# Staggered refill of the four LSTM gate banks: a separate window phase per bank, shifted input-projection blocks, and revised filler pacing

A Trainium2 kernel in Tile, reviewed for correctness before it was run.

## The reference

~~~python
import numpy as np
import jax
import jax.numpy as jnp
def _softmax(x, axis=-1):
    return jax.nn.softmax(x, axis=axis)
def _gelu(x):
    return jax.nn.gelu(x, approximate=True)
def _silu(x):
    return jax.nn.silu(x)
def _sigmoid(x):
    return jax.nn.sigmoid(x)
def _layernorm(x, axis=-1, eps=1e-05):
    m = jnp.mean(x, axis=axis, keepdims=True)
    v = jnp.var(x, axis=axis, keepdims=True)
    return (x - m) / jnp.sqrt(v + eps)
def _scatter_add(tgt, idx, src, axis=0):
    return tgt.at[idx].add(src)
def _segment_sum(src, seg, n):
    return jax.ops.segment_sum(src, seg, n)
kernel_name = 'mk_cond_resid_d2_seqx_r4_da0455'
def setup_inputs(seed: int=0):
    np.random.seed(seed)
    _w = jnp.asarray
    def _rec_inputs():
        import jax
        import jax.numpy as jnp
        _rk = jax.random.key(seed)
        x = -0.000125 + 0.9999 * jax.random.normal(jax.random.fold_in(_rk, 1), (2, 1024, 256), jnp.float32)
        _lenS = 1024 - jax.random.randint(jax.random.fold_in(_rk, 7), (2,), 0, max(1, 1024 // 4) + 1, jnp.int32)
        _lenS2 = 1024 - jax.random.randint(jax.random.fold_in(_rk, 8), (2,), 0, max(1, 1024 // 4) + 1, jnp.int32)
        cond_1024 = -0.00493535 + 1.00056 * jax.random.normal(jax.random.fold_in(_rk, 11), (2, 256), jnp.float32)
        return (x, cond_1024)
    x, cond_1024 = _rec_inputs()
    def _L0_cond_setup():
        import jax, jax.numpy as jnp
        import numpy as np
        import math
        N, T, D, H = (64, 128, 256, 256)
        key = jax.random.key(seed)
        k1, k2, k3, k4 = jax.random.split(key, 4)
        x = jax.random.normal(k1, (N, T, D), dtype=jnp.float32)
        h0 = jax.random.normal(k2, (N, H), dtype=jnp.float32)
        Wx = jax.random.normal(k3, (D, 4 * H), dtype=jnp.float32) / math.sqrt(D)
        Wh = jax.random.normal(k4, (H, 4 * H), dtype=jnp.float32) / math.sqrt(H)
        b = jnp.zeros((4 * H,), dtype=jnp.float32)
        return {'x': x, 'h0': h0, 'Wx': Wx, 'Wh': Wh, 'b': b}
    _L0_cond_all = _L0_cond_setup()
    _L0_cond_in = {k: v for k, v in _L0_cond_all.items() if k in ('Wx', 'Wh', 'b')}
    del _L0_cond_all
    def _L1_cond_setup():
        import jax, jax.numpy as jnp
        import numpy as np
        D_MODEL = 256
        D_FF = 1024
        N_EXPERTS = 8
        TOP_K = 2
        N_SHARED = 2
        B, T = (4, 512)
        key = jax.random.key(seed)
        ks = jax.random.split(key, 9)
        Hs = D_FF // 2
        Hr = D_FF // 4
        inp = {'x': jax.random.normal(ks[0], (B, T, D_MODEL), dtype=jnp.float32), 't_emb': jax.random.normal(ks[1], (B, D_MODEL), dtype=jnp.float32), 'W_router': 0.01 * jax.random.normal(ks[2], (N_EXPERTS, 2 * D_MODEL), dtype=jnp.float32), 'router_bias': jnp.zeros((N_EXPERTS,), dtype=jnp.float32), 's_w1': 0.02 * jax.random.normal(ks[3], (N_SHARED, Hs, D_MODEL), dtype=jnp.float32), 's_w3': 0.02 * jax.random.normal(ks[4], (N_SHARED, Hs, D_MODEL), dtype=jnp.float32), 's_w2': 0.02 * jax.random.normal(ks[5], (N_SHARED, D_MODEL, Hs), dtype=jnp.float32), 'r_w1': 0.02 * jax.random.normal(ks[6], (N_EXPERTS, Hr, D_MODEL), dtype=jnp.float32), 'r_w2': 0.02 * jax.random.normal(ks[7], (N_EXPERTS, D_MODEL, Hr), dtype=jnp.float32)}
        return inp
    _L1_cond_all = _L1_cond_setup()
    _L1_cond_in = {k: v for k, v in _L1_cond_all.items() if k in ('W_router', 'router_bias', 's_w1', 's_w3', 's_w2', 'r_w1', 'r_w2')}
    del _L1_cond_all
    return {'x': x, 'cond_1024': cond_1024, 'L0_cond_Wx': _L0_cond_in['Wx'], 'L0_cond_Wh': _L0_cond_in['Wh'], 'L0_cond_b': _L0_cond_in['b'], 'L1_cond_W_router': _L1_cond_in['W_router'], 'L1_cond_router_bias': _L1_cond_in['router_bias'], 'L1_cond_s_w1': _L1_cond_in['s_w1'], 'L1_cond_s_w3': _L1_cond_in['s_w3'], 'L1_cond_s_w2': _L1_cond_in['s_w2'], 'L1_cond_r_w1': _L1_cond_in['r_w1'], 'L1_cond_r_w2': _L1_cond_in['r_w2']}
def reference(x, cond_1024, L0_cond_Wx, L0_cond_Wh, L0_cond_b, L1_cond_W_router, L1_cond_router_bias, L1_cond_s_w1, L1_cond_s_w3, L1_cond_s_w2, L1_cond_r_w1, L1_cond_r_w2):
    import jax
    import jax.numpy as jnp
    def _L0_cond_ref(x, h0, Wx, Wh, b):
        import jax, jax.numpy as jnp
        import numpy as np
        import math
        N, T, D, H = (64, 128, 256, 256)
        Hdim = h0.shape[1]
        c0 = jnp.zeros_like(h0)
        xW = jnp.einsum('ntd,dk->tnk', x, Wx) + b
        def step(carry, xw_t):
            prev_h, prev_c = carry
            a = xw_t + prev_h @ Wh
            i = jax.nn.sigmoid(a[:, :Hdim])
            f = jax.nn.sigmoid(a[:, Hdim:2 * Hdim])
            o = jax.nn.sigmoid(a[:, 2 * Hdim:3 * Hdim])
            g = jnp.tanh(a[:, 3 * Hdim:])
            next_c = f * prev_c + i * g
            next_h = o * jnp.tanh(next_c)
            return ((next_h, next_c), next_h)
        _, hs = jax.lax.scan(step, (h0, c0), xW)
        return jnp.transpose(hs, (1, 0, 2))
    def _L1_cond_ref(x, t_emb, W_router, router_bias, s_w1, s_w3, s_w2, r_w1, r_w2):
        import jax, jax.numpy as jnp
        import numpy as np
        D_MODEL = 256
        D_FF = 1024
        N_EXPERTS = 8
        TOP_K = 2
        N_SHARED = 2
        B, T = (4, 512)
        Bn, Tn, C = x.shape
        N = Bn * Tn
        x_flat = x.reshape(N, C)
        t_flat = jnp.broadcast_to(t_emb[:, None, :], (Bn, Tn, C)).reshape(N, C)
        shared_out = jnp.zeros_like(x_flat)
        for e in range(N_SHARED):
            h = jax.nn.silu(x_flat @ s_w1[e].T) * (x_flat @ s_w3[e].T)
            shared_out = shared_out + h @ s_w2[e].T
        shared_out = shared_out / N_SHARED
        router_in = jnp.concatenate([x_flat, t_flat], axis=-1)
        s = jax.nn.sigmoid((router_in @ W_router.T).astype(jnp.float32))
        sel_scores = s + router_bias
        _, topk_idx = jax.lax.top_k(sel_scores, TOP_K)
        s_sel = jnp.take_along_axis(s, topk_idx, axis=1)
        denom = jnp.sum(s_sel, axis=1, keepdims=True)
        gates = jnp.where(denom > 1e-09, s_sel / (denom + 1e-09), 1.0 / TOP_K).astype(x.dtype)
        gates_full = jnp.sum(jax.nn.one_hot(topk_idx, N_EXPERTS, dtype=x.dtype) * gates[..., None], axis=1)
        routed_out = jnp.zeros_like(x_flat)
        for e in range(N_EXPERTS):
            h = jax.nn.gelu(x_flat @ r_w1[e].T, approximate=False)
            routed_out = routed_out + h @ r_w2[e].T * gates_full[:, e:e + 1]
        out = (shared_out + routed_out) / (N_SHARED + TOP_K)
        return out.reshape(Bn, Tn, C)
    x = x + _L0_cond_ref(x, cond_1024, L0_cond_Wx, L0_cond_Wh, L0_cond_b)
    x = x + _L1_cond_ref(x, cond_1024, L1_cond_W_router, L1_cond_router_bias, L1_cond_s_w1, L1_cond_s_w3, L1_cond_s_w2, L1_cond_r_w1, L1_cond_r_w2)
    return x
_drawn_inputs = setup_inputs
def setup_inputs(seed=0):
    import zlib
    import numpy as np
    out = dict(_drawn_inputs(seed))
    spreads = {'L0_cond_b': (0.0, 0.1), 'L1_cond_router_bias': (0.0, 0.737)}
    factors = {'cond_1024': 8.0,
     'L1_cond_W_router': 8.0,
     'L1_cond_s_w1': 8.0,
     'L1_cond_s_w3': 8.0,
     'L1_cond_s_w2': 8.0,
     'L1_cond_r_w1': 5.933,
     'L1_cond_r_w2': 5.759}
    for name, (base, spread) in spreads.items():
        noise = np.random.default_rng([zlib.crc32(name.encode()), seed]).standard_normal(out[name].shape)
        drawn = base * np.exp(spread * noise) if base else spread * noise
        out[name] = jnp.asarray(drawn.astype(out[name].dtype))
    for name, factor in factors.items():
        out[name] = (out[name] * factor).astype(out[name].dtype)
    return out
~~~

## The kernel before

This version passed the check below.

~~~python
from collections import deque
from contextlib import ExitStack
import concourse.bass as bass
import concourse.tile as tile
from concourse import mybir
from concourse.masks import make_identity
from concourse._compat import with_exitstack
F32 = mybir.dt.float32
BF16 = mybir.dt.bfloat16
AF = mybir.ActivationFunctionType
ALU = mybir.AluOpType
AX = mybir.AxisListType
PSUM = bass.MemoryType.PSUM
P = 128
N = 2
T = 1024
D = 256
K = D // P
Q = 4
ROWS = P // Q
TB = ROWS // N
XB = 128
LOAD = 2
E = 8
HR = 256
NS = 2
HS = 512
TOP_K = 2
LAST = 32
GROUPS = [128] * 3 + [32] + [128] * 3 + [64] * 3 + [LAST]
PACES = [128] * 6 + [60, 60, 48, 27, 0]
FILL_BANKS = 2
ROOM = 4
ASIDE = 0.19
WARM = 5
FETCH = 256
EARLY = 12
STEP = 137
FROM, UPTO = 72, 140
WAITS = (
    0, 1, 12, 13, 14, 15, 15, 16, 17, 18, 19, 20, 21, 22, 23, 24, 25, 26, 27, 28, 29,
    30, 31, 31, 32, 33, 34, 35, 36, 37, 38, 39, 40, 41, 42, 43, 44, 45, 46, 47, 47,
    48, 49, 50, 51, 52, 53, 54, 55, 56, 57, 58, 59, 60, 61, 62, 63, 63, 64, 65, 66,
    67, 68, 69, 70, 71, 72, 73, 74, 75, 76, 77, 78, 79, 79, 80, 81, 82, 83, 84, 85,
    86, 87, 88, 89, 90, 91, 92, 93, 94, 95, 95, 96, 97, 98, 99, 100, 101, 102, 103,
    104, 105, 106, 107, 108, 109, 110, 111, 111, 112, 113, 114, 115, 116, 117, 118,
    119, 120, 121, 122, 123, 124, 125, 126, 127, 127, 128, 129, 130, 131, 132, 133,
    134, 135, 136, 137, 138, 139, 140, 141, 142, 143, 143, 144, 145, 146, 147, 148,
    149, 149, 150, 151, 152, 153, 154, 155, 156, 157, 157, 158, 159, 159, 160, 160,
    161, 162, 163, 164, 165, 165, 166, 167, 168, 169, 170, 171, 172, 173, 174, 175,
    175, 176, 177, 178, 179, 180, 181, 181, 182, 183, 184, 185, 185, 186, 187, 188,
    189, 189, 190, 191, 191, 192, 193, 193, 194, 195, 196, 197, 197, 198, 199, 200,
    201, 201, 202, 203, 204, 205, 206, 207, 207, 208, 209, 210, 211, 212, 213, 214,
    215, 216, 217, 218, 218, 219, 220, 221, 222, 223, 223, 224, 225, 226, 227, 228,
    229, 230, 231, 232, 233, 234, 235, 236, 237, 238, 239, 239, 240, 241, 242, 243,
    244, 245, 246, 247, 248, 249, 250, 251, 252, 253, 254, 255, 255, 256, 257, 258,
    259, 260, 261, 262, 263, 264, 265, 266, 267, 268, 269, 270, 271, 271, 272, 273,
    274, 275, 276, 277, 278, 279, 280, 281, 282, 283, 284, 285, 286, 287, 287, 288,
    289, 290, 291, 292, 293, 294, 295, 296, 297, 298, 299, 300, 301, 302, 303, 303,
    304, 305, 306, 307, 308, 309, 310, 311, 312, 313, 314, 315, 316, 317, 318, 319,
    319, 320, 321, 322, 323, 324, 325, 326, 327, 328, 329, 330, 331, 332, 333, 334,
    335, 335, 336, 337, 338, 339, 340, 341, 342, 343, 344, 345, 346, 347, 348, 349,
    350, 351, 351, 352, 353, 354, 355, 356, 357, 358, 359, 360, 361, 362, 363, 364,
    365, 366, 367, 367, 368, 369, 370, 371, 372, 373, 374, 375, 376, 377, 378, 379,
    380, 381, 382, 383, 383, 384, 385, 386, 387, 388, 389, 390, 391, 392, 393, 394,
    395, 396, 397, 398, 399, 399, 400, 401, 402, 403, 404, 405, 406, 407, 408, 409,
    410, 411, 412, 413, 414, 415, 415, 416, 417, 418, 419, 419, 420, 421, 421, 422,
    423, 423, 424, 425, 425, 427, 428, 430, 431, 431, 432, 433, 433, 434, 435, 435,
    436, 437, 437, 438, 439, 439, 440, 441, 444, 447, 447, 448, 449, 450, 451, 452,
    453, 454, 455, 456, 457, 460, 462, 463, 463, 464, 465, 466, 467, 468, 469, 470,
    471, 472, 473, 474, 475, 476, 479, 479, 480, 481, 482, 483, 484, 485, 486, 487,
    488, 489, 490, 491, 492, 493, 494, 495, 495, 496, 497, 498, 499, 500, 501, 502,
    503, 504, 505, 506, 507, 508, 509, 510, 511, 511, 512, 513, 514, 515, 516, 517,
    518, 519, 520, 521, 521, 522, 523, 526, 527, 527, 528, 529, 529, 530, 531, 532,
    533, 534, 535, 536, 537, 538, 539, 540, 541, 542, 543, 543, 544, 545, 546, 547,
    548, 549, 550, 551, 552, 553, 554, 555, 556, 557, 558, 559, 559, 560, 561, 562,
    563, 564, 565, 566, 567, 568, 569, 570, 571, 572, 573, 574, 575, 575, 576, 577,
    578, 579, 580, 581, 582, 583, 584, 585, 586, 587, 588, 589, 590, 591, 591, 592,
    593, 594, 595, 596, 597, 598, 599, 600, 601, 602, 603, 604, 605, 606, 607, 607,
    608, 609, 610, 611, 612, 613, 614, 615, 616, 617, 618, 619, 620, 621, 622, 623,
    623, 624, 625, 626, 627, 628, 629, 630, 631, 632, 633, 634, 635, 636, 637, 638,
    639, 639, 640, 641, 642, 643, 644, 645, 646, 647, 648, 649, 650, 651, 652, 653,
    654, 655, 655, 656, 657, 658, 659, 660, 661, 662, 663, 664, 665, 666, 667, 668,
    669, 670, 671, 671, 672, 673, 674, 675, 676, 677, 678, 679, 680, 681, 682, 683,
    684, 685, 686, 687, 687, 688, 689, 690, 691, 692, 693, 694, 695, 696, 697, 698,
    699, 700, 701, 702, 703, 703, 704, 705, 706, 707, 708, 709, 710, 711, 712, 713,
    714, 715, 716, 717, 718, 719, 719, 720, 721, 722, 723, 724, 725, 726, 727, 728,
    729, 730, 731, 732, 733, 734, 735, 735, 736, 737, 738, 739, 740, 741, 742, 743,
    744, 745, 746, 747, 748, 749, 750, 751, 751, 752, 753, 754, 755, 756, 757, 758,
    759, 760, 761, 762, 763, 764, 765, 766, 767, 767, 768, 769, 770, 771, 772, 773,
    774, 775, 776, 777, 778, 779, 780, 781, 782, 783, 783, 784, 785, 786, 787, 788,
    789, 790, 791, 792, 793, 794, 795, 796, 797, 798, 799, 799, 800, 801, 802, 803,
    804, 805, 805, 806, 807, 807, 808, 809, 810, 811, 812, 814, 815, 815, 816, 817,
    817, 818, 819, 819, 820, 821, 821, 822, 823, 823, 824, 825, 825, 826, 827, 828,
    830, 831, 831, 832, 833, 833, 834, 835, 835, 836, 837, 837, 838, 839, 840, 841,
    843, 845, 846, 847, 847, 848, 849, 850, 851, 852, 853, 854, 855, 856, 857, 858,
    859, 860, 861, 862, 862, 863, 863, 864, 865, 866, 867, 868, 869, 870, 871, 872,
    873, 874, 875, 878, 879, 879, 880, 881, 882, 883, 884, 885, 886, 887, 888, 889,
    891, 895, 895, 896, 897, 898, 899, 900, 901, 902, 903, 904, 905, 907, 910, 911,
    911, 912, 913, 914, 915, 916, 917, 918, 919, 920, 921, 922, 923, 924, 925, 926,
    927, 927, 928, 929, 930, 931, 932, 933, 934, 935, 936, 937, 938, 940, 943, 943,
    944, 945, 946, 947, 948, 949, 950, 951, 952, 953, 954, 956, 958, 959, 959, 960,
    961, 962, 963, 964, 965, 966, 967, 968, 970, 971, 972, 973, 974, 975, 975, 976,
    977, 978, 979, 980, 981, 982, 983, 984, 985, 986, 987, 988, 989, 990, 991, 991,
    992, 993, 994, 994, 997, 999, 1001, 1003, 1004, 1006, 1007, 1007, 1009, 1011,
    1017, 1019, 1020, 1021, 1022,
)
ISSUED = -188
OUT_SCALE = 1.0 / (NS + TOP_K)
RSQRT2 = 0.7071067811865476
BLOCKS = [
    (0, 0, 0), (0, 0, 1), (1, 0, 0), (1, 0, 1), (1, 1, 0), (0, 1, 0), (0, 1, 1), (1, 1, 1)
]
class Fill:
    def __init__(self):
        self.pe, self.act, self.dve = deque(), deque(), deque()
        self.aside = deque()
        self.last = False
        self.issued = ISSUED
        self.step = 0
        self.banks = FILL_BANKS
    def add(self, queue, cost, fn, lag):
        queue.append((self.step + lag, cost, fn))
    def to_act(self, cost, fn, lag=0):
        self.add(self.act, cost, fn, lag)
    def to_dve(self, cost, fn, lag=1, late=False):
        self.dve.append((self.step + lag, cost, fn, late))
    def run_dve(self, budget):
        while True:
            ready, cost, fn, late = self.dve[0] if self.dve else (0, 0.0, None, True)
            if fn and ready <= self.step and cost <= budget and not (late and self.aside):
                self.dve.popleft()
            elif self.aside and budget >= ASIDE:
                cost, fn = ASIDE, self.aside.popleft()
            else:
                return
            budget -= cost
            fn()
    def run(self, queue, budget):
        while queue and queue[0][0] <= self.step and queue[0][1] <= budget:
            _, cost, fn = queue.popleft()
            budget -= cost
            fn()
    def ready_pe(self, count, room):
        done, banks = 0, self.banks
        for opens, cost, _ in self.pe:
            if done == count or opens > banks or cost > room:
                break
            banks -= opens
            room -= cost
            done += 1
        return done
    def run_pe(self, count, room):
        done = 0
        while (
            done < count and self.pe
            and self.pe[0][0] <= self.banks and self.pe[0][1] <= room
        ):
            opens, cost, fn = self.pe.popleft()
            room -= cost
            self.banks -= opens
            fn()
            done += 1
        return done
    def let_go(self):
        self.banks += 1
@with_exitstack
def lstm_moe_kernel(
    ctx: ExitStack,
    tc: tile.TileContext,
    xT: bass.AP,
    condT: bass.AP,
    wx: bass.AP,
    wh: bass.AP,
    b: bass.AP,
    wrT: bass.AP,
    rbias: bass.AP,
    s_w1T: bass.AP,
    s_w3T: bass.AP,
    s_w2T: bass.AP,
    r_w1T: bass.AP,
    r_w2T: bass.AP,
    out: bass.AP,
):
    nc = tc.nc
    const = ctx.enter_context(tc.tile_pool(name="const", bufs=1))
    wx_sb = const.tile([P, K, 4 * D], F32, name="wx_sb")
    wh_sb = const.tile([P, K, 4 * D], F32, name="wh_sb")
    cond_sb = const.tile([P, K, N], F32, name="cond_sb")
    xT_sb = const.tile([P, K, T, N], F32, name="xT_sb")
    b_sb = const.tile([P, 4 * D // P], F32, name="b_sb")
    xT_v = xT.rearrange("(k p) t n -> p k t n", p=P)
    def load_x(t0, t1):
        for k in range(K):
            nc.sync.dma_start(out=xT_sb[:, k, t0:t1, :], in_=xT_v[:, k, t0:t1, :])
    for k in range(K):
        nc.scalar.dma_start(out=wx_sb[:, k, :], in_=wx[k * P : (k + 1) * P, :])
    load_x(0, TB)
    nc.sync.dma_start(out=b_sb, in_=b)
    nc.sync.dma_start(out=cond_sb, in_=condT.rearrange("(k p) n -> p k n", p=P))
    for k in range(K):
        nc.sync.dma_start(out=wh_sb[:, k, :], in_=wh[k * P : (k + 1) * P, :])
    load_x(TB, XB)
    wr_sb = const.tile([P, 2 * K, E], F32, name="wr_sb")
    rb_sb = const.tile([P, E], F32, name="rb_sb")
    w1_sb = const.tile([P, K, NS * HS], F32, name="w1_sb")
    w3_sb = const.tile([P, K, NS * HS], F32, name="w3_sb")
    w2_sb = const.tile([P, NS * HS // P, D], F32, name="w2_sb")
    r1_sb = const.tile([P, K, E * HR], F32, name="r1_sb")
    r2_sb = const.tile([P, E * HR // P, D], F32, name="r2_sb")
    rest = deque()
    def later(dst, src):
        rest.append((dst, src))
    def load_next():
        dst, src = rest.popleft()
        at = dst[0:1]
        while len(at.shape) > 2:
            at = at[:, 0]
        nc.vector.memset(at[:, 0:1], 0.0)
        nc.sync.dma_start(out=dst, in_=src)
    for k in range(K):
        later(xT_sb[:, k, XB : 2 * XB, :], xT_v[:, k, XB : 2 * XB, :])
    later(wr_sb, wrT.rearrange("(k p) e -> p k e", p=P))
    later(rb_sb, rbias.to_broadcast([P, E]))
    for k in range(K):
        for c in range(0, NS * HS, D):
            later(w1_sb[:, k, c : c + D], s_w1T[k * P : (k + 1) * P, c : c + D])
            later(w3_sb[:, k, c : c + D], s_w3T[k * P : (k + 1) * P, c : c + D])
    for k in range(K):
        for c in range(0, HR * E, D):
            later(r1_sb[:, k, c : c + D], r_w1T[k * P : (k + 1) * P, c : c + D])
    w2_v = s_w2T.rearrange("(c p) d -> p c d", p=P)
    r2_v = r_w2T.rearrange("(c p) d -> p c d", p=P)
    for c in range(NS * HS // P):
        later(w2_sb[:, c, :], w2_v[:, c, :])
    for c in range(E * HR // P):
        later(r2_sb[:, c, :], r2_v[:, c, :])
    for t0 in range(2 * XB, T, XB):
        for k in range(K):
            cols = slice(t0, t0 + XB)
            later(xT_sb[:, k, cols, :], xT_v[:, k, cols, :])
    SHARED = OUT_SCALE / NS
    ident = const.tile([P, P], F32, name="ident")
    make_identity(nc, ident)
    zero = const.tile([P, TB, K, N], F32, name="zero")
    nc.vector.memset(zero, 0.0)
    ident_s = const.tile([P, P], F32, name="ident_s")
    nc.vector.tensor_scalar(ident_s, ident, 1.0 / SHARED, None, ALU.mult)
    fold = const.tile([P, P // 2], F32, name="fold")
    nc.vector.tensor_add(fold, ident[:, : P // 2], ident[:, P // 2 :])
    rev = const.tile([P, E], F32, name="rev")
    nc.gpsimd.iota(
        rev,
        pattern=[[-1, E]],
        base=E,
        channel_multiplier=0,
        allow_small_or_imprecise_dtypes=True,
    )
    x2T = const.tile([P, K, T, N], F32, name="x2T")
    gates_ps = ctx.enter_context(tc.tile_pool(name="gates_ps", bufs=1, space=PSUM))
    fill_ps = ctx.enter_context(tc.tile_pool(name="fill_ps", bufs=FILL_BANKS, space=PSUM))
    cells_ps = ctx.enter_context(tc.tile_pool(name="cells_ps", bufs=1, space=PSUM))
    stepp = ctx.enter_context(tc.tile_pool(name="step", bufs=3))
    inputs = ctx.enter_context(tc.tile_pool(name="inputs", bufs=2))
    stepsp = ctx.enter_context(tc.tile_pool(name="steps", bufs=2))
    hidden = ctx.enter_context(tc.tile_pool(name="hidden", bufs=1))
    work = ctx.enter_context(tc.tile_pool(name="work", bufs=3))
    route = ctx.enter_context(tc.tile_pool(name="route", bufs=2))
    fill = Fill()
    def product(*operands, **how):
        fill.issued += 4
        nc.tensor.matmul(*operands, **how)
    def bank():
        if fill.last:
            pool, name = behind[0]
            behind.rotate(-1)
        else:
            pool, name = fill_ps, "ps_f"
        return pool.tile([P, 2, 256], F32, name=name)
    behind = deque([
        (gates_ps, "ps00"), (fill_ps, "ps_f"), (gates_ps, "ps01"),
        (gates_ps, "ps10"), (fill_ps, "ps_f"), (gates_ps, "ps11"),
    ])
    cond_lg = const.tile([P, E], F32, name="cond_lg")
    x2 = x2T.rearrange("p k t n -> p k (t n)")
    out_tn = out.rearrange("n t d -> t n d")
    def condition_scores(lg, k):
        product(
            lg, cond_b[:, k].rearrange("p s n -> p (s n)"), wr_sb[:, K + k, :],
            start=(k == 0), stop=(k == K - 1), skip_group_check=True,
        )
        if k == K - 1:
            fill.to_dve(0.25, lambda: keep_scores(lg))
    def keep_scores(lg):
        nc.vector.tensor_copy(cond_lg, lg)
        fill.let_go()
    def experts(t0, S):
        W = N * S
        NT = max(1, W // P)
        two = t0 + S == T
        PT = P if two else min(P, W)
        lag = 0 if two else 1
        mov = [x2[:, k, N * t0 : N * t0 + W] for k in range(K)]
        st = {}
        def lhs(k, i):
            return toks(mov[k], i)
        def toks(a, i):
            return a[:, i * P : i * P + min(P, W)]
        def scores(i):
            if i == 0:
                st["lg"] = bank()[:PT, :, :E]
            for r in range(0, PT, W):
                for k in range(K):
                    product(
                        st["lg"][r : min(r + W, PT), i, :], lhs(k, i), wr_sb[:, k, :],
                        start=(k == 0), stop=(k == K - 1),
                    )
            if i == NT - 1:
                fill.to_dve(0.2, add_condition)
        def big(name):
            return route.tile([P, NT, E], F32, name=name)[:PT]
        def small(name):
            return route.tile([P, NT], F32, name=name)[:PT]
        def wide(a):
            return a.unsqueeze(2).to_broadcast([PT, NT, E])
        def add_condition():
            st["z"] = big("z")
            nc.vector.tensor_add(
                st["z"], st["lg"][:, :NT, :], cond_lg[:PT].unsqueeze(1).to_broadcast([PT, NT, E])
            )
            fill.let_go()
            fill.to_act(0.25, squash, lag=1)
        def squash():
            st["s"] = big("s")
            nc.scalar.activation(st["s"], st["z"], AF.Sigmoid)
            fill.aside.extend(choose())
        def choose():
            s = st["s"]
            rev_w = rev[:PT].unsqueeze(1).to_broadcast([PT, NT, E])
            ops = []
            sel0 = big("sel")
            ops.append(lambda: nc.vector.tensor_tensor(
                sel0, s, rb_sb[:PT].unsqueeze(1).to_broadcast([PT, NT, E]), ALU.add))
            sel = sel0
            hots = []
            for j in range(TOP_K):
                m, eq, pos = small(f"m{j}"), big(f"eq{j}"), big(f"pos{j}")
                first, hot = small(f"first{j}"), big(f"hot{j}")
                ops.append(lambda m=m, sel=sel: nc.vector.tensor_reduce(m, sel, AX.X, ALU.max))
                ops.append(lambda eq=eq, sel=sel, m=m: nc.vector.tensor_tensor(
                    eq, sel, wide(m), ALU.is_equal))
                ops.append(lambda pos=pos, eq=eq: nc.vector.tensor_tensor(pos, eq, rev_w, ALU.mult))
                ops.append(lambda first=first, pos=pos: nc.vector.tensor_reduce(
                    first, pos, AX.X, ALU.max))
                ops.append(lambda hot=hot, pos=pos, first=first: nc.vector.tensor_tensor(
                    hot, pos, wide(first), ALU.is_equal))
                hots.append(hot)
                if j + 1 < TOP_K:
                    left = big(f"left{j}")
                    ops.append(lambda left=left, hot=hot, sel=sel: nc.vector.scalar_tensor_tensor(
                        left, hot, -3.0e38, sel, ALU.mult, ALU.add))
                    sel = left
            hot, picked = big("hot"), big("picked")
            den, ok, den_e, rec = small("den"), small("ok"), small("den_e"), small("rec")
            rec_ok, even = small("rec_ok"), small("even")
            scaled, evened, gate = big("scaled"), big("evened"), big("gate")
            st["gate"] = gate
            g = OUT_SCALE / 2
            ops += [
                lambda: nc.vector.tensor_add(hot, hots[0], hots[1]),
                lambda: nc.vector.tensor_mul(picked, hot, s),
                lambda: nc.vector.tensor_reduce(den, picked, AX.X, ALU.add),
                lambda: nc.vector.tensor_scalar(ok, den, 1e-9, None, ALU.is_gt),
                lambda: nc.vector.tensor_scalar(den_e, den, 1e-9, None, ALU.add),
                lambda: nc.vector.reciprocal(rec, den_e),
                lambda: nc.vector.scalar_tensor_tensor(rec_ok, rec, g, ok, ALU.mult, ALU.mult),
                lambda: nc.vector.tensor_scalar(
                    even, ok, -g / TOP_K, g / TOP_K, ALU.mult, ALU.add),
                lambda: nc.vector.tensor_tensor(scaled, picked, wide(rec_ok), ALU.mult),
                lambda: nc.vector.tensor_tensor(evened, hot, wide(even), ALU.mult),
                lambda: nc.vector.tensor_add(gate, scaled, evened),
            ]
            if two:
                st["gates"] = gates = route.tile([P, E // 2], F32, name="gates")
                for odd in range(2):
                    rows = slice(odd * W, (odd + 1) * W)
                    own = gate[rows, 0].rearrange("p (e g) -> p g e", g=2)[:, odd]
                    ops.append(lambda rows=rows, own=own: nc.vector.tensor_copy(gates[rows], own))
            return ops
        C = 2 * 256 // W
        def up(b, j):
            i, k = divmod(j, K)
            w, c = r1_sb, b * C - 2 * NS * HS // P + i
            if c < 0:
                w, c = (w1_sb, w3_sb)[i // (C // 2)], b * C // 2 + i % (C // 2)
            if j == 0:
                if b == 0:
                    st["h_s"] = hidden.tile([P, NS * HS // P, N * P], F32, name="h_s")
                    st["h_r"] = hidden.tile([P, E * HR // P, N * P], F32, name="h_r")
                st["up"] = bank().rearrange("p m (c w) -> p (m c) w", w=W)
            ps = st["up"]
            rows = W if two else P
            for r in range(0, P, rows):
                product(
                    ps[r : r + rows, i, :], w[:, k, c * P + r : c * P + r + rows], mov[k],
                    start=(k == 0), stop=(k == K - 1), skip_group_check=True,
                )
            if j == K * C - 1:
                if w is r1_sb:
                    er = work.tile([P, 2, N * P], F32, name="er")
                    er = er.rearrange("p m (c w) -> p (m c) w", w=W)
                    c -= C - 1
                    if two:
                        fill.to_act(0.4, lambda: routed_act(c, ps, er, 0, C // 2))
                        fill.to_act(0.4, lambda: routed_act(c, ps, er, C // 2, C))
                    else:
                        fill.to_act(0.65, lambda: routed_act(c, ps, er, 0, C))
                else:
                    fill.to_act(0.4, lambda: shared_act(c + 1 - C // 2, ps))
        def shared_act(c, ps):
            sg = work.tile([P, N * P], F32, name="sg").rearrange("p (c w) -> p c w", w=W)
            y = work.tile([P, N * P], F32, name="y").rearrange("p (c w) -> p c w", w=W)
            one, other = ps[:, : C // 2], ps[:, C // 2 :]
            nc.scalar.activation(sg, one, AF.Sigmoid)
            fill.to_dve(0.4, lambda: nc.vector.tensor_mul(y, one, sg), lag=lag)
            def gate():
                nc.vector.tensor_mul(st["h_s"][:, c : c + C // 2, :W], other, y)
                fill.let_go()
            fill.to_dve(0.4, gate, lag=lag)
        def routed_act(c, ps, er, i0, i1):
            nc.scalar.activation(er[:, i0:i1], ps[:, i0:i1], AF.Erf, scale=RSQRT2)
            for i in range(i0, i1, C // 2):
                fill.to_dve(0.4, lambda i=i: routed_gate(c, ps, er, i), lag=lag)
        def routed_gate(c, ps, er, i):
            j = i + C // 2
            nc.vector.scalar_tensor_tensor(
                st["h_r"][:, c + i : c + j, :W], er[:, i:j], 1.0, ps[:, i:j], ALU.add, ALU.mult
            )
            if j == C:
                fill.let_go()
        def shared_down(i, c):
            if c < 0:
                st["down"] = bank()[:PT]
                x_kqj = st["down"][:, 0, :].rearrange("p (q k j) -> p k q j", q=Q, k=K)
                for k in range(K):
                    product(
                        x_kqj[:, k], lhs(k, i), ident_s,
                        start=(k == 0), stop=False, skip_group_check=True,
                    )
                return
            last = c == NS * HS // P - 1
            product(
                st["down"][:, 0, :], toks(st["h_s"][:, c, :], i), w2_sb[:, c, :],
                start=False, stop=last, skip_group_check=True,
            )
            if last:
                ps = st["down"]
                fill.to_dve(0.45, lambda: begin_sum(i, ps))
        def begin_sum(i, ps):
            st["acc", i] = work.tile([P, D], F32, name="acc")[:PT]
            nc.vector.tensor_scalar(st["acc", i], ps[:, 0, :], SHARED, None, ALU.mult)
            fill.let_go()
        def routed_down(i, e2, j):
            if j == 0:
                st["down"] = bank()[:PT]
            ps, half, h = st["down"], j // (HR // P), j % (HR // P)
            c = (2 * e2 + half) * (HR // P) + h
            product(
                ps[:, half, :], toks(st["h_r"][:, c, :], i), r2_sb[:, c, :],
                start=(h == 0), stop=(h == HR // P - 1), skip_group_check=True,
            )
            if j == 2 * (HR // P) - 1:
                for half in range(2):
                    fill.to_dve(0.5, lambda half=half: add_expert(i, 2 * e2 + half, ps[:, half, :]), late=True)
        def add_expert(i, e, ps):
            acc = st["acc", i]
            nc.vector.scalar_tensor_tensor(
                acc, ps, st["gate"][:, i, e : e + 1], acc, ALU.mult, ALU.add
            )
            if e % 2:
                fill.let_go()
            if e == E - 1:
                t = t0 + i * (P // N)
                nc.sync.dma_start(out=out_tn[t : t + PT // N], in_=acc)
        def last_shared_down(c):
            if c < 0:
                st["down"] = bank()
                x_kqj = st["down"][:, 0, :].rearrange("p (q k j) -> p k q j", q=Q, k=K)
                for k in range(K):
                    product(
                        x_kqj[k * W : (k + 1) * W, k], mov[k], ident_s,
                        start=True, stop=False, skip_group_check=True,
                    )
                return
            ps, n = st["down"], NS * HS // P
            for g in range(2):
                product(
                    ps[g * W : (g + 1) * W, 0, :], st["h_s"][:, c + g, :W], w2_sb[:, c + g, :],
                    start=False, stop=(c + 2 == n), skip_group_check=True,
                )
            if c + 2 == n:
                fill.to_dve(0.45, lambda: begin_sum(0, ps), lag=0)
        def last_routed_down(e2):
            ps = bank()
            for h in range(HR // P):
                for g in range(2):
                    c = (2 * e2 + g) * (HR // P) + h
                    product(
                        ps[g * W : (g + 1) * W, 0, :], st["h_r"][:, c, :W], r2_sb[:, c, :],
                        start=(h == 0), stop=(h == HR // P - 1), skip_group_check=True,
                    )
            fill.to_dve(0.5, lambda: last_add(e2, ps), lag=0, late=True)
        def last_add(e2, ps):
            acc = st["acc", 0]
            if e2 < E // 2 - 1:
                cols = [slice(0, D)]
            else:
                cols = [slice(0, P), slice(P, D)]
                total = work.tile([P, D], F32, name="y")[:W]
            for i, c in enumerate(cols):
                nc.vector.scalar_tensor_tensor(
                    acc[:, c], ps[:, 0, c], st["gates"][:, e2 : e2 + 1], acc[:, c],
                    ALU.mult, ALU.add,
                )
                if len(cols) > 1:
                    both = bank()[:W, 0, :P]
                    product(both, fold, acc[:, c], start=True, stop=True)
                    nc.scalar.activation(total[:, c], both, AF.Copy)
                    nc.sync.dma_start(out=out_tn[t0 : t0 + S][:, :, c], in_=total[:, c])
            fill.let_go()
        ups = [
            (int(j == 0), W // P if W > P else 1, lambda b=b, j=j: up(b, j))
            for b in range((2 * NS * HS + E * HR) // P // C)
            for j in range(K * C)
        ]
        if two:
            fill.pe.append((1, 1, lambda: scores(0)))
            fill.pe.extend(ups)
            fill.pe.extend(
                (int(c < 0), 2, lambda c=c: last_shared_down(c))
                for c in range(-2, NS * HS // P, 2)
            )
            fill.pe.extend((1, 2, lambda e2=e2: last_routed_down(e2)) for e2 in range(E // 2))
            return
        units = [(int(i == 0), 1, lambda i=i: scores(i)) for i in range(NT)]
        units += ups
        for i in range(NT):
            units += [
                (int(c < 0), 2, lambda i=i, c=c: shared_down(i, c))
                for c in range(-1, NS * HS // P)
            ]
            for e2 in range(E // 2):
                units += [
                    (int(j == 0), 2, lambda i=i, e2=e2, j=j: routed_down(i, e2, j))
                    for j in range(2 * (HR // P))
                ]
        fill.pe.extend(units)
    EDGE = ROWS - N
    hs = []
    for i in range(2):
        flat = const.tile([P, K, TB * ROWS + ROWS], F32, name=f"h{i}")
        nc.gpsimd.memset(flat, 0.0)
        hs.append(flat)
    def h_cols(t):
        at = EDGE + t % TB * ROWS
        return hs[t // TB % 2][:, :, at : at + N]
    def h_window(t, k):
        at = EDGE + t % TB * ROWS - N * (t % TB)
        return hs[t // TB % 2][:, k, at : at + ROWS]
    x = xT_sb.rearrange("p k t n -> p k (t n)")
    blocks = {}
    made = set()
    def keep_inputs(blk, tile_, w0, w1, ps):
        nc.scalar.activation(
            blocks[blk][:, tile_, w0:w1], ps[:, : w1 - w0],
            AF.Identity, bias=b_sb[:, tile_ : tile_ + 1],
        )
        made.update((blk, tile_, w) for w in range(w0, w1, ROWS))
    def input_product(blk, tile_, k, w0, w1, ps):
        rows = P if w1 - w0 > P else ROWS
        for r in range(0, P, rows):
            product(
                ps[r : r + rows, : w1 - w0],
                wx_sb[:, k, tile_ * P + r : tile_ * P + r + rows],
                x[:, k, blk * N * XB + w0 : blk * N * XB + w1],
                start=(k == 0), stop=(k == K - 1), skip_group_check=True,
            )
    def queue_inputs(blk, w0=0):
        if w0 == 0:
            blocks[blk] = inputs.tile([P, 2 * Q, N * XB], F32, name="inputs")
        st = {}
        def unit(i, j):
            if j == 0:
                st["ps"] = bank()
            ps = st["ps"]
            input_product(blk, 2 * i + j // K, j % K, w0, N * XB, ps[:, j // K])
            if j == 2 * K - 1:
                fill.to_act(0.5, lambda: keep_inputs(blk, 2 * i, w0, N * XB, ps[:, 0]))
                fill.to_act(0.5, lambda: last(2 * i + 1, ps))
        def last(tile_, ps):
            keep_inputs(blk, tile_, w0, N * XB, ps[:, 1])
            fill.let_go()
        fill.pe.extend(
            (int(j == 0), 2, lambda i=i, j=j: unit(i, j)) for i in range(Q) for j in range(2 * K)
        )
    def inject(grp, m, pair):
        blk, g = divmod(grp, XB // TB)
        w = slice(g * ROWS, (g + 1) * ROWS)
        for q in range(Q):
            tile_ = 4 * m + 2 * (q // 2) + pair
            assert (blk, tile_, g * ROWS) in made
            product(
                ps[m][pair][q * ROWS : (q + 1) * ROWS], blocks[blk][:, tile_, w],
                ident[:, q % 2 * 64 : q % 2 * 64 + 64],
                start=True, stop=False, skip_group_check=True,
            )
    banks = [
        [gates_ps.tile([P, 4, P], F32, name=f"ps{m}{pair}") for pair in range(2)] for m in range(K)
    ]
    ps, turned = [[[a[:, j, :64] for a in b] for b in banks] for j in range(2)]
    busy = banks[0][0][:, 2:]
    def residual(grp, u0, u1):
        t0 = grp * TB - 1
        nc.vector.tensor_add(
            x2T[:, :, t0 + u0 : t0 + u1, :],
            xT_sb[:, :, t0 + u0 : t0 + u1, :],
            hs[grp % 2][:, :, EDGE : EDGE + TB * ROWS].rearrange(
                "p k (u r) -> p k u r", r=ROWS
            )[:, :, u0:u1, :N],
        )
    PAIRS = [(m, pair) for m in range(K) for pair in range(2)]
    ends, e0 = {}, 0
    for S, pace in zip(GROUPS, PACES):
        ends[e0 + S - 1] = (e0, S, pace)
        e0 += S
    assert e0 == T
    def results():
        flat = stepsp.tile([P, TB, K, 8 * N], F32, name="results")
        sgm = flat[:, :, :, : 6 * N].rearrange("p u m (a n z) -> p u m a n z", n=N, z=2)
        gf = flat[:, :, :, 6 * N :].rearrange("p u m (n z) -> p u m n z", z=2)
        for m in range(K):
            nc.scalar.activation(sgm[:, :, m, 0, :, 0], zero[:, :, m], AF.Copy)
        return sgm, gf
    nc.scalar.activation(stepp.tile([P, N], F32, name="seen0"), zero[:, 0, 0], AF.Sigmoid)
    nxt_results = results()
    cells = [cells_ps.tile([P, 3, N, 2], F32, name=f"c{m}") for m in range(K)]
    c_prev = [cells[m][:, 1] for m in range(K)]
    for m in range(K):
        nc.vector.memset(cells[m], 0.0)
    nc.vector.tensor_copy(h_cols(0), cond_sb)
    cond_b = const.tile([P, K, P // N, N], F32, name="cond_b")
    nc.vector.tensor_copy(cond_b, cond_sb.unsqueeze(2).to_broadcast([P, K, P // N, N]))
    for i in range(WARM):
        product(
            busy, ident, ident.unsqueeze(1).to_broadcast([P, 2, P]),
            start=(i == 0), stop=False, skip_group_check=True,
        )
    blocks[0] = inputs.tile([P, 2 * Q, N * XB], F32, name="inputs")
    for i in range(Q):
        first = bank()
        for j in range(2 * K):
            input_product(0, 2 * i + j // K, j % K, 0, ROWS, first[:, j // K])
        for j in range(2):
            keep_inputs(0, 2 * i + j, 0, ROWS, first[:, j])
    for m, pair in PAIRS:
        inject(0, m, pair)
    due = 12
    for t in range(T):
        fill.step = t
        grp, u = divmod(t, TB)
        if u == 0:
            sgm, gf = nxt_results
        if t == 1:
            queue_inputs(0, ROWS)
        if t == XB // 2:
            queue_inputs(1)
            due = XB
        if t == T - 1:
            residual(grp, int(t - TB in ends), TB)
        seen = set()
        for k, m, pair in BLOCKS:
            for q in range(Q):
                w0 = q * D + m * P + pair * 64
                product(
                    ps[m][pair][q * ROWS : (q + 1) * ROWS], h_window(t, k), wh_sb[:, k, w0 : w0 + 64],
                    start=False, stop=(u == TB - 1 and (m, pair) in seen), skip_group_check=True,
                )
            seen.add((m, pair))
        rows = slice(N * u, N * (u + 1))
        gates = [[a.rearrange("p (a r) -> p a r", r=ROWS)[:, :, rows] for a in b] for b in turned]
        c_new = [cells[m][:, t % 2] for m in range(K)]
        def transpose(m, pair):
            nc.vector.transpose(turned[m][pair], ps[m][pair])
        def squash(m):
            nc.scalar.activation(sgm[:, u, m, 2, :, 1], gates[m][0][:, 0], AF.Sigmoid)
            nc.scalar.activation(gf[:, u, m, :, 0], gates[m][0][:, 1], AF.Tanh)
        def squash_late(m):
            nc.scalar.activation(sgm[:, u, m, :2, :, 1], gates[m][1], AF.Sigmoid)
        def forget(m):
            nc.vector.tensor_mul(gf[:, u, m, :, 1], sgm[:, u, m, 2, :, 1], c_prev[m][:, :, 1])
        def cell(m):
            nc.vector.tensor_tensor_scan(
                c_new[m].rearrange("p n z -> p (n z)"),
                sgm[:, u, m, 0].rearrange("p n z -> p (n z)"),
                gf[:, u, m].rearrange("p n z -> p (n z)"),
                0.0, ALU.mult, ALU.add,
            )
        def squash_cell(m):
            nc.scalar.activation(cells[m][:, 2, :, 0], c_new[m][:, :, 1], AF.Tanh)
        def output(m):
            nc.vector.tensor_mul(h_cols(t + 1)[:, m], sgm[:, u, m, 1, :, 1], cells[m][:, 2, :, 0])
        transpose(0, 0)
        squash(0)
        transpose(0, 1)
        squash_late(0)
        transpose(1, 0)
        squash(1)
        forget(0)
        transpose(1, 1)
        squash_late(1)
        cell(0)
        squash_cell(0)
        forget(1)
        cell(1)
        squash_cell(1)
        for m in range(K):
            output(m)
        left = max(1, due - t)
        count = -(-len(fill.pe) // left)
        feeds = u == TB - 1 and t < T - 1
        room = ROOM // 2 if feeds else ROOM
        done = fill.ready_pe(count, room)
        fill.run_pe(count, room)
        if not done:
            product(
                busy, ident, ident.unsqueeze(1).to_broadcast(busy.shape),
                start=False, stop=False, skip_group_check=True,
            )
        fill.issued += WAITS.count(t)
        if feeds:
            for m, pair in PAIRS:
                inject((t + 1) // TB, m, pair)
        to_go = (TB - 2 - u) % TB
        then = -(fill.issued + to_go * STEP) % FETCH
        short = -(-max(0, then - UPTO if then > UPTO else then + FETCH - UPTO if then < FROM else 0) // 4)
        pads = -(-short // (to_go + 1)) if t < T - TB else 0
        while pads or not EARLY < -fill.issued % FETCH < FETCH - 2:
            product(
                busy[:ROWS, 0, :ROWS], ident[:, :ROWS], ident[:, :ROWS],
                start=False, stop=False, skip_group_check=True,
            )
            pads = max(0, pads - 1)
        if u == TB // 2 and t + TB < T:
            nxt_results = results()
        else:
            fill.run(fill.act, 0.9)
        c_prev = c_new
        if rest and t % LOAD == 0:
            load_next()
        if t == 2 * TB:
            lg = bank()[:, 0, :E]
            fill.banks -= 1
            fill.pe.extend((0, 1, lambda k=k: condition_scores(lg, k)) for k in range(K))
        if (t + 1) % XB == 0 and t + 1 + XB < T:
            queue_inputs((t + 1) // XB + 1)
        if u < TB - 1:
            fill.run_dve(0.5)
            continue
        if t < T - 1:
            residual(grp, int(grp == 0 or t - TB in ends), TB)
        if t in ends:
            residual(grp + 1, 0, 1)
            if t == T - 1:
                drain(fill)
                fill.last = True
                fill.banks += 4
            t0, S, pace = ends[t]
            experts(t0, S)
            due = t + pace
    drain(fill)
def drain(fill):
    while fill.pe or fill.act or fill.dve or fill.aside:
        fill.step += 1
        fill.run_pe(4, 100)
        fill.run(fill.act, 100.0)
        fill.run_dve(1.2)
def kernel(
    x,
    cond_1024,
    L0_cond_Wx,
    L0_cond_Wh,
    L0_cond_b,
    L1_cond_W_router,
    L1_cond_router_bias,
    L1_cond_s_w1,
    L1_cond_s_w3,
    L1_cond_s_w2,
    L1_cond_r_w1,
    L1_cond_r_w2,
):
    import numpy as np
    import concourse.bacc as bacc
    from concourse.bass_utils import run_bass_kernel_spmd
    def units(w):
        w = np.asarray(w)
        return w.reshape(Q, K, ROWS, -1).swapaxes(0, 1).reshape(w.shape)
    def early(w):
        w = np.asarray(w)
        return w.reshape(-1, 4, D)[:, [1, 3, 0, 2]].reshape(w.shape)
    def gates(w):
        w = early(w)
        return w.reshape(-1, 4, Q, K, ROWS).transpose(0, 2, 3, 1, 4).reshape(w.shape)
    def inputs(w):
        w = early(w)
        w6 = w.reshape(-1, 2, 2, 2, 2, K, ROWS)
        return w6.transpose(0, 5, 3, 1, 4, 2, 6).reshape(w.shape)
    def up(w):
        return units(np.asarray(w).transpose(2, 0, 1).reshape(D, -1))
    def down(w):
        return np.asarray(w).transpose(0, 2, 1).reshape(-1, D)
    wr = np.asarray(L1_cond_W_router).T
    ins = {
        "xT": units(np.asarray(x).transpose(2, 1, 0)),
        "condT": units(np.asarray(cond_1024).T),
        "wx": inputs(units(L0_cond_Wx)),
        "wh": gates(units(L0_cond_Wh)),
        "b": inputs(np.asarray(L0_cond_b).reshape(1, -1)).reshape(-1, P).T,
        "wrT": np.concatenate([units(wr[:D]), units(wr[D:])]),
        "rbias": np.asarray(L1_cond_router_bias).reshape(1, -1),
        "s_w1T": up(L1_cond_s_w1),
        "s_w3T": up(L1_cond_s_w3),
        "s_w2T": down(L1_cond_s_w2),
        "r_w1T": up(L1_cond_r_w1),
        "r_w2T": down(L1_cond_r_w2),
    }
    nc = bacc.Bacc("TRN2", target_bir_lowering=False, num_devices=1)
    arrays, args = {}, []
    for name, a in ins.items():
        a = np.ascontiguousarray(a)
        arrays[f"in_{name}_dram"] = a
        args.append(
            nc.dram_tensor(
                f"in_{name}_dram", a.shape, mybir.dt.from_np(a.dtype), kind="ExternalInput"
            ).ap()
        )
    args.append(nc.dram_tensor("out_dram", (N, T, D), F32, kind="ExternalOutput").ap())
    with tile.TileContext(nc) as tc:
        with tc.manual_schedule():
            lstm_moe_kernel(tc, *args)
    r = run_bass_kernel_spmd(nc, [arrays], core_ids=[0])
    return r.results[0]["out_dram"]
~~~

## The change

The four PSUM gate banks used to be reloaded with input projections together, every 16 steps, which made one step in 16 long. The change gives each (m, pair) bank its own phase (7, 10, 13, 16), so each reload falls on a different step. The projection blocks are stored shifted per tile, so that every steady-state reload reads an aligned 32-column slice. A short ninth block covers the tail, and the filler padding on the tensor engine is re-tuned around the new reload points.

~~~diff
--- before.py
+++ after.py
@@ -33,11 +33,11 @@
 ROOM = 4
 ASIDE = 0.19
 WARM = 5
 FETCH = 256
-EARLY = 12
-STEP = 137
-FROM, UPTO = 72, 140
+EARLY = 10
+MORE = 18
+END = 136
 WAITS = (
     0, 1, 12, 13, 14, 15, 15, 16, 17, 18, 19, 20, 21, 22, 23, 24, 25, 26, 27, 28, 29,
     30, 31, 31, 32, 33, 34, 35, 36, 37, 38, 39, 40, 41, 42, 43, 44, 45, 46, 47, 47,
     48, 49, 50, 51, 52, 53, 54, 55, 56, 57, 58, 59, 60, 61, 62, 63, 63, 64, 65, 66,
@@ -563,10 +563,10 @@
         hs.append(flat)
     def h_cols(t):
         at = EDGE + t % TB * ROWS
         return hs[t // TB % 2][:, :, at : at + N]
-    def h_window(t, k):
-        at = EDGE + t % TB * ROWS - N * (t % TB)
+    def h_window(t, k, place):
+        at = EDGE + t % TB * ROWS - N * place
         return hs[t // TB % 2][:, k, at : at + ROWS]
     x = xT_sb.rearrange("p k t n -> p k (t n)")
     blocks = {}
     made = set()
@@ -574,44 +574,61 @@
         nc.scalar.activation(
             blocks[blk][:, tile_, w0:w1], ps[:, : w1 - w0],
             AF.Identity, bias=b_sb[:, tile_ : tile_ + 1],
         )
-        made.update((blk, tile_, w) for w in range(w0, w1, ROWS))
+        made.update((blk, tile_, w) for w in range(w0, w1))
     def input_product(blk, tile_, k, w0, w1, ps):
         rows = P if w1 - w0 > P else ROWS
+        x0 = blk * N * XB - shift(tile_)
         for r in range(0, P, rows):
             product(
                 ps[r : r + rows, : w1 - w0],
                 wx_sb[:, k, tile_ * P + r : tile_ * P + r + rows],
-                x[:, k, blk * N * XB + w0 : blk * N * XB + w1],
+                x[:, k, x0 + w0 : x0 + w1],
                 start=(k == 0), stop=(k == K - 1), skip_group_check=True,
             )
-    def queue_inputs(blk, w0=0):
-        if w0 == 0:
+    def tokens(blk, tile_):
+        s = shift(tile_)
+        return (s if blk == 0 else 0), (s if blk == T // XB else N * XB)
+    def queue_inputs(blk, made_to=0):
+        if not made_to:
             blocks[blk] = inputs.tile([P, 2 * Q, N * XB], F32, name="inputs")
         st = {}
         def unit(i, j):
             if j == 0:
                 st["ps"] = bank()
             ps = st["ps"]
-            input_product(blk, 2 * i + j // K, j % K, w0, N * XB, ps[:, j // K])
+            tile_ = 2 * i + j // K
+            w0, w1 = tokens(blk, tile_)
+            w0 += made_to
+            if w0 < w1:
+                input_product(blk, tile_, j % K, w0, w1, ps[:, j // K])
             if j == 2 * K - 1:
-                fill.to_act(0.5, lambda: keep_inputs(blk, 2 * i, w0, N * XB, ps[:, 0]))
+                fill.to_act(0.5, lambda: keep(2 * i, ps[:, 0]))
                 fill.to_act(0.5, lambda: last(2 * i + 1, ps))
+        def keep(tile_, ps):
+            w0, w1 = tokens(blk, tile_)
+            if w0 + made_to < w1:
+                keep_inputs(blk, tile_, w0 + made_to, w1, ps)
         def last(tile_, ps):
-            keep_inputs(blk, tile_, w0, N * XB, ps[:, 1])
+            keep(tile_, ps[:, 1])
             fill.let_go()
         fill.pe.extend(
             (int(j == 0), 2, lambda i=i, j=j: unit(i, j)) for i in range(Q) for j in range(2 * K)
         )
-    def inject(grp, m, pair):
-        blk, g = divmod(grp, XB // TB)
-        w = slice(g * ROWS, (g + 1) * ROWS)
+    def phase(m, pair):
+        return 7 + 3 * (2 * m + pair)
+    def shift(tile_):
+        return N * (TB - phase(tile_ // 4, tile_ % 2))
+    def inject(t, m, pair):
+        to = min(T, t + TB)
         for q in range(Q):
             tile_ = 4 * m + 2 * (q // 2) + pair
-            assert (blk, tile_, g * ROWS) in made
+            blk, w0 = divmod(N * t + shift(tile_), N * XB)
+            w1 = w0 + N * (to - t)
+            assert all((blk, tile_, w) in made for w in range(w0, w1))
             product(
-                ps[m][pair][q * ROWS : (q + 1) * ROWS], blocks[blk][:, tile_, w],
+                ps[m][pair][q * ROWS : q * ROWS + w1 - w0], blocks[blk][:, tile_, w0:w1],
                 ident[:, q % 2 * 64 : q % 2 * 64 + 64],
                 start=True, stop=False, skip_group_check=True,
             )
     banks = [
@@ -658,14 +675,16 @@
     blocks[0] = inputs.tile([P, 2 * Q, N * XB], F32, name="inputs")
     for i in range(Q):
         first = bank()
         for j in range(2 * K):
-            input_product(0, 2 * i + j // K, j % K, 0, ROWS, first[:, j // K])
+            w0 = shift(2 * i + j // K)
+            input_product(0, 2 * i + j // K, j % K, w0, w0 + ROWS, first[:, j // K])
         for j in range(2):
-            keep_inputs(0, 2 * i + j, 0, ROWS, first[:, j])
+            w0 = shift(2 * i + j)
+            keep_inputs(0, 2 * i + j, w0, w0 + ROWS, first[:, j])
     for m, pair in PAIRS:
         inject(0, m, pair)
-    due = 12
+    due = 8
     for t in range(T):
         fill.step = t
         grp, u = divmod(t, TB)
         if u == 0:
@@ -676,19 +695,28 @@
             queue_inputs(1)
             due = XB
         if t == T - 1:
             residual(grp, int(t - TB in ends), TB)
+        place = {mp: t if t < phase(*mp) else (t - phase(*mp)) % TB for mp in PAIRS}
+        feeds = [mp for mp in PAIRS if (t + 1 - phase(*mp)) % TB == 0 and t + 1 < T]
         seen = set()
         for k, m, pair in BLOCKS:
             for q in range(Q):
                 w0 = q * D + m * P + pair * 64
                 product(
-                    ps[m][pair][q * ROWS : (q + 1) * ROWS], h_window(t, k), wh_sb[:, k, w0 : w0 + 64],
-                    start=False, stop=(u == TB - 1 and (m, pair) in seen), skip_group_check=True,
+                    ps[m][pair][q * ROWS : (q + 1) * ROWS],
+                    h_window(t, k, place[m, pair]), wh_sb[:, k, w0 : w0 + 64],
+                    start=False, stop=((m, pair) in feeds and (m, pair) in seen),
+                    skip_group_check=True,
                 )
             seen.add((m, pair))
-        rows = slice(N * u, N * (u + 1))
-        gates = [[a.rearrange("p (a r) -> p a r", r=ROWS)[:, :, rows] for a in b] for b in turned]
+        gates = [
+            [
+                turned[m][pair].rearrange("p (a n) -> p a n", n=ROWS)[
+                    :, :, N * place[m, pair] : N * (place[m, pair] + 1)
+                ] for pair in range(2)
+            ] for m in range(K)
+        ]
         c_new = [cells[m][:, t % 2] for m in range(K)]
         def transpose(m, pair):
             nc.vector.transpose(turned[m][pair], ps[m][pair])
         def squash(m):
@@ -726,31 +754,26 @@
         for m in range(K):
             output(m)
         left = max(1, due - t)
         count = -(-len(fill.pe) // left)
-        feeds = u == TB - 1 and t < T - 1
-        room = ROOM // 2 if feeds else ROOM
+        room = ROOM if not feeds else ROOM - 1
         done = fill.ready_pe(count, room)
         fill.run_pe(count, room)
         if not done:
             product(
                 busy, ident, ident.unsqueeze(1).to_broadcast(busy.shape),
                 start=False, stop=False, skip_group_check=True,
             )
+        for m, pair in feeds:
+            inject(t + 1, m, pair)
         fill.issued += WAITS.count(t)
-        if feeds:
-            for m, pair in PAIRS:
-                inject((t + 1) // TB, m, pair)
-        to_go = (TB - 2 - u) % TB
-        then = -(fill.issued + to_go * STEP) % FETCH
-        short = -(-max(0, then - UPTO if then > UPTO else then + FETCH - UPTO if then < FROM else 0) // 4)
-        pads = -(-short // (to_go + 1)) if t < T - TB else 0
-        while pads or not EARLY < -fill.issued % FETCH < FETCH - 2:
+        near = [any((s - phase(*mp)) % TB == 0 for mp in PAIRS) for s in (t + 2, t + 3)]
+        early, end = EARLY + MORE * any(near), END if near[0] else FETCH - 2
+        while early > -fill.issued % FETCH or end < -fill.issued % FETCH < (END + 16 if near[0] else FETCH):
             product(
                 busy[:ROWS, 0, :ROWS], ident[:, :ROWS], ident[:, :ROWS],
                 start=False, stop=False, skip_group_check=True,
             )
-            pads = max(0, pads - 1)
         if u == TB // 2 and t + TB < T:
             nxt_results = results()
         else:
             fill.run(fill.act, 0.9)
@@ -760,9 +783,9 @@
         if t == 2 * TB:
             lg = bank()[:, 0, :E]
             fill.banks -= 1
             fill.pe.extend((0, 1, lambda k=k: condition_scores(lg, k)) for k in range(K))
-        if (t + 1) % XB == 0 and t + 1 + XB < T:
+        if (t + 1) % XB == 0 and t + 1 + XB <= T:
             queue_inputs((t + 1) // XB + 1)
         if u < TB - 1:
             fill.run_dve(0.5)
             continue
~~~

## The check

The check is the build for the chip, then a run in the instruction-level simulator with its race detector on. The run must end, and the outputs must be finite and agree with the reference within bounds. The ways it can end:

A. it passes
B. a data race: two accesses to the same memory (SBUF, PSUM or DRAM) that nothing orders, a PSUM bank conflict among them
C. a semaphore race: a wait that different increments can meet, or an increment or clear that is not ordered with a wait and can change what the wait sees
D. deadlock or hang: instructions wait on each other for ever, whether the build finds the cycle, the simulator stops, or the run times out
E. NaN or inf turns up in an output or on the way
F. wrong values: finite, but they differ from the reference by more than the check allows
G. a read of memory that was never written or still holds another tile's data, or an access out of bounds
H. the build refuses the kernel: no space, an operand or instruction that the hardware rules do not allow, or a check of the builder such as low-precision accumulation
I. the chip stops the program with an error

## The review, before the run

**Recurrent window.** `h_window` now starts at 30+32u−2·place and is 32 columns wide.
- For place 0..15 it spans at least column 32u and ends by 62+32u. It holds only its own h, at offset 2·place. The previous slot ends at 32u−1 and the next begins at 62+32u.
- The extremes are 0 and 542, inside the 544 columns. All other columns keep the zeros of `memset(flat, 0.0)`.

**Place against refill.** Place is t before the phase and (t−phase)%16 after it.
- `feeds` fires at t=6, 9, 12, 15 and every 16 steps after that. It never fires earlier, since t+1−phase = −16 would need t<0.
- So `inject(t + 1, ...)` always precedes a step with place 0. `gates` slices each bank with its own place, the same one the matmul used.

**Shifted blocks.** Shifts are 18, 12, 6 and 0 columns. Token column c sits at c+shift, matching `x0 = blk * N * XB - shift(tile_)`.
- Steady injections start at multiples of 32, so none crosses a 256-column block. The initial fill reads x columns 0..31 for every tile.
- The tail injections at t=1015, 1018 and 1021 land at position 2048: block 8, widths 18, 12, 6. `tokens(8, ...)` makes exactly those.
- Tiles 5 and 7 have width 0 and are skipped in both product and copy. `<= T` queues block 8 at t=895.

**The `made` assertion, first trip.** Units run two per step from t=1, and ACT does one 0.5 copy per step.
- Tile 0 is kept at t=2, tile 1 at t=3, tile 2 at t=4 and tile 3 at t=5. The t=6 feed needs tiles 0 and 2; the t=9 feed needs 1 and 3.
- Step t=6 has room 3, so it runs one unit. Step t=8 skips ACT for `results()`. Tiles 4, 5, 6, 7 follow at t=7, 9, 10, 11, before the feeds at t=12 and t=15. The margin holds.

**Later blocks.** Block b is first needed at step 128b−10.
- Block 1 is queued at t=64 and needed at 118. Blocks 2 to 4 enter ahead of that step's expert group.
- Blocks 5 to 8 queue behind a backlog due at 543, 671, 799 and 923, and are needed at 630, 758, 886 and 1014. `room = ROOM - 1` costs about three two-cost units per 16 steps, so the group queued at 799 may slip a few steps; the slack is tens of steps.

**Slots.** `inputs` has two buffers. Block b reuses the slot of b−2, whose last read is emitted at step 128(b−1)−17, before the new block is queued. Fill-bank counts over the first trip go 2,1,0,1,0,1,0,1,2, so no bank is opened without a free one.

**PSUM state.** Each gate tile is a full bank, and every quadrant is restarted by its own `start=True`.
- The 18-, 12- and 6-row tail injections leave the other rows of the quadrant unnamed. The next recurrent matmul writes all 32 rows before the transpose reads them.
- Those rows get zero or finite stale sums, and belong to steps past T. By the Trainium skill's PSUM page the bits are kept per quadrant and column, which is harmless here.
- `busy` shares bank (0,0) but only columns 256 and up, as before.

**Ordering.** Transposes, gate reads, injections and fillers all go through Tile-tracked tiles in program order, so no new unordered access appears. The `x` slices move earlier in time, onto data already loaded.

**Pad loop.** Each product adds 4 to `fill.issued`, so the remainder falls and leaves both forbidden ranges. It terminates.

**Least trusted place.** `stop=((m, pair) in feeds and ...)`: at t=1023 `feeds` is empty, so the last gate chains end without a stop, where the old code set one.
- The next user of bank ps00 is `scores(0)`, which starts a group without `skip_group_check`. The Trainium skill's PSUM page says the last-matmul flag has no observable effect on hardware.
- Only a builder or simulator group check that also counts skipped matmuls would object. The earlier code already read open groups in 15 steps of 16 and never closed the `busy` chain.

Chances: A 82%, B 2%, C 1%, D 2%, E 1%, F 4%, G 2%, H 5%, I 1%.

Forecast: A

## The result

The version passed the check.

## An earlier try

An earlier version of this change read memory that it had not written, or went out of bounds:

~~~text
RuntimeError: Attempt to read data for psum tensor ps00_128 (id: 1) accessed memory that's partially uninitialized
~~~

From that version to this one:

~~~diff
--- before.py
+++ after.py
@@ -620,7 +620,7 @@
     def shift(tile_):
         return N * (TB - phase(tile_ // 4, tile_ % 2))
     def inject(t, m, pair):
-        to = min(T, t + TB if t else phase(m, pair))
+        to = min(T, t + TB)
         for q in range(Q):
             tile_ = 4 * m + 2 * (q // 2) + pair
             blk, w0 = divmod(N * t + shift(tile_), N * XB)
~~~

## Why

The change gives each gate bank its own refill step. For the result to stay right, row, window and injected column must agree for each bank. `place` is computed once per step. It feeds both `h_window(t, k, place[m, pair])` and the `gates` slice, so the row where the recurrent term lands is the row that is read.

**The first fill decided the earlier try.** That version used `t + TB if t else phase(m, pair)`. At t=0 it injected 7, 10, 13 and 16 steps, which is 14, 20, 26 and 32 rows per quadrant. For bank (0, 0) rows 14 to 31 of each quadrant stayed unwritten in the gate columns. The warm-up products do not help, because `busy = banks[0][0][:, 2:]` covers only columns 256 and up.

The step-0 recurrent matmul names all 32 rows with `start=False`. The Trainium skill's PSUM page says the written bit behaves as one per 32-partition quadrant and column, so rows the injection never named count as written and the matmul adds to them. The simulator refused a read of `ps00_128` as partially uninitialized.

The present line `to = min(T, t + TB)` injects 32 rows everywhere at t=0. The rows past the phase hold projections that no `gates` slice reads before the next refill. Their only use is to be written.

**The tail still injects narrow.** The last refills are for steps 1015, 1018 and 1021, with 18, 12 and 6 rows. The remaining rows were written by every earlier refill, so the recurrent matmul adds zeros from `h_window` to old finite sums. At t=1023 the places are 8, 5 and 2, so the last rows read are 17, 11 and 5, all inside the injection. In the earlier try a narrow injection was the first write to a bank's gate columns, and that version failed.

**Blocks.** The shifts are 18, 12, 6 and 0 columns, and `divmod(N * t + shift(tile_), N * XB)` gives multiples of 32 in the steady state. No refill straddles two blocks. The tail refills fall in a ninth block, which exists because the guard became `<= T`. With the old `<`, block 8 would not be queued and the `made` assertion would stop the build (not run). The two `inputs` slots suffice: block 6 is last read by the refill emitted at t=879, and block 8 is queued at t=895.

**Supply in time.** The first refill is emitted at t=6 and needs tiles 0 and 2 past the initial 32 columns. The units run two per step from t=1, so tile 0 is kept at t=2 and tile 2 at t=4; by the same count the old `due = 12` would also give two units per step up to t=5 (not run). The assertion is evaluated while the code is emitted, so the successful build shows that every column was kept before its injection.

**Bits and order.** Each `start=True` clears the whole bank in its own quadrant. The only accumulation that matters there is the gate chain being restarted. `busy` loses its bits but is never read. Injections follow the step's matmuls, transposes and gate reads in code order on the same tracked tiles.

**Not settled.** The error text does not say whether the refused read was the accumulating matmul or the transpose after it, nor at which step. The matmul is the likelier place: had it overwritten those rows, the transpose would have found them written. No run isolates the slots, the shifts or the missing `stop` at t=1023; the passing run shows only that none of them tripped the check.

## On a chip

The filler counts tied to `FETCH`, `WAITS`, `EARLY` and `END` affect only timing, and nothing shown says whether they help on a chip. The simulator marks unwritten PSUM, while by the same PSUM page a chip keeps what earlier kernels left there and raises no error, so the earlier try's fault would be silent on a chip (not run). By the code it would not reach the outputs either, since no `gates` slice reads those rows before the next refill.

## The review in hindsight

The forecast was right. The checks that decided it were the agreement of `place` between `h_window` and `gates`, the 32-column alignment of the shifted refills, the ninth block, and the trip-by-trip count behind the `made` assertion.

One argument was too weak: "The next recurrent matmul writes all 32 rows before the transpose reads them." That sentence would also have cleared the earlier try, which failed, because the matmul adds rather than overwrites in rows an injection left unnamed. The needed fact is that earlier full refills had written those rows, and that the t=0 fill is full width. The review's "finite stale sums" comes close, and it noted that the initial fill covers 32 columns, but it did not tie that width to initialisation.

The doubt about the missing `stop` at t=1023 came to nothing in the run.

## What to carry to other kernels

When a change narrows the first matmul of a PSUM accumulation, compare its rows with those of the accumulating matmuls that follow, quadrant by quadrant. In a quadrant and column that it does write, the rows it leaves out are added to on trn2, not overwritten, so check that they hold written, finite data even if nobody uses the result. Check the first fill and the tail separately: a narrow start can be fine at the end of a loop and fail on a fresh bank.
